# A change to a kernel

A Trainium2 kernel in Tile. Each change is traced through the code before it is run; then its result is given, and at the end why.

## The inputs

From the reference program:

~~~python
kernel_name = 'mk_recurrent_d2_jaxref_r4_2f8faf'
~~~

The reference program's inputs, by name, type and shape:

~~~text
L0_attn_x: float32 [2, 2048, 256]
L0_attn_qkv_w: float32 [256, 768]
L0_attn_qkv_b: float32 [768]
L0_attn_rq_w: float32 [256, 64]
L0_attn_rq_b: float32 [64]
L0_attn_rkv_w: float32 [256, 128]
L0_attn_rkv_b: float32 [128]
L0_attn_rout_w: float32 [64, 256]
L0_attn_rout_b: float32 [256]
L0_attn_out_w: float32 [256, 256]
L0_attn_out_b: float32 [256]
L0_attn_gl_w: float32 [16, 1]
L0_attn_gr_w: float32 [16, 1]
L0_ffn_Wr: float32 [8, 256]
L0_ffn_W1: float32 [8, 256, 1024]
L0_ffn_b1: float32 [8, 1024]
L0_ffn_Wo: float32 [1024, 256]
L0_ffn_bo: float32 [256]
L0_ffn_gamma: float32 [256]
L0_ffn_beta: float32 [256]
L1_attn_ln1_g: float32 [256]
L1_attn_ln1_b: float32 [256]
L1_attn_w_qkv: float32 [256, 768]
L1_attn_b_qkv: float32 [768]
L1_attn_w_out: float32 [256, 256]
L1_attn_b_out: float32 [256]
L1_attn_ln2_g: float32 [256]
L1_attn_ln2_b: float32 [256]
L1_attn_w1: float32 [256, 1024]
L1_attn_b1: float32 [1024]
L1_attn_w2: float32 [1024, 256]
L1_attn_b2: float32 [256]
L1_ffn_wqkv: float32 [2, 256, 1536]
L1_ffn_q_scale: float32 [2, 64]
L1_ffn_k_scale: float32 [2, 64]
L1_ffn_wo: float32 [2, 512, 256]
L1_ffn_ln_g: float32 [2, 256]
L1_ffn_ln_b: float32 [2, 256]
L1_ffn_w1: float32 [2, 256, 1364]
L1_ffn_b1: float32 [2, 1364]
L1_ffn_w2: float32 [2, 682, 256]
L1_ffn_b2: float32 [2, 256]
~~~

## The kernel

This version passes the check below. Parts that the changes do not touch are left out, as marked.

~~~python
from contextlib import ExitStack
import concourse.bass as bass
import concourse.tile as tile
from concourse import mybir
from concourse._compat import with_exitstack
F32 = mybir.dt.float32
AF = mybir.ActivationFunctionType
ALU = mybir.AluOpType
AX = mybir.AxisListType
P = 128
B, S, D = 2, 2048, 256
NT = B * S // P
TPB = S // P
GT = 4
GW = GT * P
NG = NT // GT
GPB = NG // B
E, FF = 8, 1024
I32 = mybir.dt.int32
FT = NT + E - 1
DH, INNER, HID = 64, 512, 682
HC = 6
BIG = 1e30
CAP = 1e29
# ... lines 25 to 36 stand in the diff
    cst = sb(const, [P, io["cst"].shape[1]], "cst")
    nc.sync.dma_start(cst, io["cst"])
    ident = cst[:, 0:128]
    mask_a = cst[:, 128:320], cst[:, 320:512]
    mask_c, mask_d, mask_lat = cst[:, 512:640], cst[:, 640:832], cst[:, 832:960]
    desc = cst[:, 960:968]
    before = cst[:, 968:1096]
    starts = cst[:, 1096 : 1096 + NT]
    places = cst[:, 1096 + NT : 1096 + NT + FT]
    cols = sb(const, io["cols"].shape, "cols")
    nc.sync.dma_start(cols, io["cols"])
    nhalf = sb(const, [P, 16], "nhalf")
# ... lines 49 to 55 stand in the diff
        else:
# ... lines 57 to 62 stand in the diff
        for i, pieces in enumerate(tiles):
            st = sb(pool, [P, 2, 6], "ln_st", 2)
            for j, piece in enumerate(pieces):
                nc.vector.bn_stats(st[:, j, :], piece)
            nc.vector.bn_aggr(mv[:, i, :], st[:, 0 : len(pieces), :].rearrange("p a b -> p (a b)"))
        rs = sb(pool, [P, GT], "ln_rs", 3)
        nc.gpsimd.tensor_scalar(rs[:, 0:n], mv[:, 0:n, 1], eps, 1.0, ALU.add, ALU.mult)
        nc.gpsimd.tensor_tensor(rs[:, 0:n], rs[:, 0:n], nhalf[:, 0:n], ALU.pow)
        return mv, rs
    def normalize(out, in_, mv, rs, i):
        nc.vector.tensor_scalar(out, in_, mv[:, i, 0:1], rs[:, i : i + 1], ALU.subtract, ALU.mult)
    def transposed(out, tiles, scale=None, shift=None):
        for c in range(2):
            tp = bank("tp")
            for t in range(GT):
                nc.tensor.transpose(tp[:, t * P : (t + 1) * P], tiles(t, c), ident)
            if scale is None:
                copy(c, out[:, c, :], tp)
            elif c:
# ... lines 82 to 87 stand in the diff
        def push(self, weigh, collect):
            got = weigh()
            self.flush()
            self.last = lambda: collect(got)
        def flush(self):
            if self.last is not None:
                last, self.last = self.last, None
                last()
    def soften(pr, sc, mask, mn):
        nc.vector.tensor_tensor_reduce(pr, sc, mask, 1.0, CAP, ALU.add, ALU.min, mn)
    def weigh16(pool, q, kT, bi, nk, mask, strips, zs, blk):
        banks = [bank("s") for _ in strips]
        k0 = P + 64 * (bi - nk + 1)
        for v in range(2):
            for sc, s in zip(banks, strips):
                nc.tensor.matmul(
                    sc[:, 192 * v : 192 * v + 64 * nk],
                    lhsT=q[32 * s : 32 * s + 32, v, bi, :, :].rearrange("p e q -> p (e q)"),
                    rhs=kT[32 * s : 32 * s + 32, v, k0 : k0 + 64 * nk],
# ... lines 107 to 109 left out
        prs = []
# ... lines 111 to 128 left out
    def turned(pool, prs):
        pts = []
        for pr in prs:
            nk = pr.shape[1]
            tp = bank("tp")
            for k in range(nk):
                nc.tensor.transpose(
                    tp[:, k * P : (k + 1) * P], pr[:, k, :, :].rearrange("p v j -> p (v j)"), ident
                )
            pt = sb(pool, [P, nk, P], "pt", 4)
            copies[0] += 1
            copy(copies[0], pt.rearrange("p k q -> p (k q)"), tp[:, 0 : nk * P])
            pts.append(pt)
        return pts
    def collect16(pool, prs, strips, acc, blk, nk, vs):
        pts = turned(pool, prs)
# ... lines 145 to 156 left out
    def divided(pool, acc, zs, guard):
# ... lines 158 to 163 left out
        tp = bank("tp").rearrange("p (v b n) -> p v b n", v=2, b=2)
# ... lines 165 to 197 left out
        mm = bank("s")[:, 0 : 2 * P].rearrange("p (b n) -> p b n", b=2)
# ... lines 199 to 218 left out
    def project_out(pool, o, w):
        tp = bank("tp")
        for b in range(2):
            nc.tensor.transpose(tp[:, b * P : (b + 1) * P], o[:, b, :], ident)
        oT = sb(pool, [P, 2, 2, 64], "oT")
        nc.scalar.copy(oT.rearrange("p e b q -> p b e q"), tp[:, 0 : 2 * P].rearrange("p (b e q) -> p b e q", b=2, e=2))
        mm = bank("s")[:, 0:D]
        for e in range(2):
            nc.tensor.matmul(
                mm, lhsT=oT[:, e, :, :].rearrange("p b q -> p (b q)"), rhs=w[:, e, :], start=(e == 0), stop=(e == 1)
            )
        return mm
    def load_halves(pool, name):
        n = io[name].shape[-1]
# ... lines 233 to 236 left out
    def load_rows(pool, name):
        t = sb(pool, [P, io[name].shape[-1]], name, 1)
        nc.sync.dma_start(t, io[name].to_broadcast([P, io[name].shape[-1]]))
        return t
    xin = io["L0_attn_x"].rearrange("b (n p) d -> p (b n) d", p=P)
# ... lines 242 to 247 stand in the diff
    Wo = sb(l0, [P, FF // P, D], "Wo")
    xsort = dram.tile([FT * P, D], F32, name="xsort")
    ysort = dram.tile([FT * P, D], F32, name="ysort")
    wr = sb(l0, [P, 2, E], "wr")
    nc.sync.dma_start(wr, io["WrT"].rearrange("(k p) e -> p k e", p=P))
    bo_ = load_rows(l0, "rows_b")
    bo, gamma, beta = (bo_[:, 256 * i : 256 * (i + 1)] for i in range(3))
    def prep(g):
        xg = xn[:, g * GT : (g + 1) * GT, :]
        nc.sync.dma_start(xg, xin[:, g * GT : (g + 1) * GT, :])
        mv, rs = ln_stats(l0, [[xg[:, t, :]] for t in range(GT)], 1e-5)
        for t in range(GT):
            normalize(xg[:, t, :], xg[:, t, :], mv, rs, t)
        xT = xTa[:, :, g * GW : (g + 1) * GW]
        transposed(xT, lambda t, c: xg[:, t, c * P : (c + 1) * P])
        lg = bank("s")[:, 0 : GT * E].rearrange("p (t e) -> p t e", t=GT)
# ... lines 264 to 275 left out
    def route():
# ... lines 277 to 281 left out
        total = bank("s")[:, 0 : NT * E]
        nc.tensor.matmul(total, lhsT=ones, rhs=flat, start=True, stop=True)
# ... lines 284 to 297 left out
        tiles = sb(l0, [P, E], "tiles")
# ... lines 299 to 311 left out
        at = sb(l0, [P, NT], "at")
# ... lines 313 to 327 left out
    def expert_input(i, exi):
        e = nc.sync.value_load(exi[0:1, i : i + 1], min_val=0, max_val=E - 1)
        w = sb(pm, [P, 2 * FF + FF // P], "w1", 3)
        nc.sync.dma_start(w, io["W1b"][bass.ds(e, 1), :, :].rearrange("o p n -> p (o n)"))
        xs = sb(pm, [P, D], "xs", 3)
        nc.sync.dma_start(xs, xsort[i * P : (i + 1) * P, :])
        tp = bank("tp")
# ... lines 335 to 360 left out
        mm = bank("acc")
# ... lines 362 to 366 left out
    def combine(g, ati):
# ... lines 368 to 370 left out
        for t in range(GT):
            y = sb(pm, [P, D], "yt", 4)
            nc.gpsimd.indirect_dma_start(
                y, None, ysort, bass.IndirectOffsetOnAxis(ap=ati[:, g * GT + t : g * GT + t + 1], axis=0)
# ... lines 375 to 377 left out
        mv, rs = ln_stats(l0, [[xb[:, t, :]] for t in range(GT)], 1e-12)
        for t in range(GT):
            y = xb[:, t, :]
            normalize(y, y, mv, rs, t)
            nc.vector.tensor_tensor(y, y, gamma, ALU.mult)
            nc.vector.tensor_tensor(y, y, beta, ALU.add)
        nc.scalar.activation(xb, xb, AF.Silu)
# ... lines 385 to 390 stand in the diff
    ):
        zero = sb(wa, [P, D], "zero")
        nc.vector.memset(zero, 0.0)
        prep(0)
        wqkv = sb(wa, [P, 2, 3 * D], "wqkv")
        nc.sync.dma_start(wqkv, io["L0_attn_qkv_w"].rearrange("(k p) n -> p k n", p=P))
# ... lines 397 to 410 left out
        nc.vector.tensor_scalar(brq[:, 0:1], cc("a_brq", p=64), cc("even", p=64), None, ALU.mult)
# ... lines 412 to 417 left out
        pipe = Pipe()
        kT = v_prev = pooled = rk = None
        for g in range(NG):
            gi = g % GPB
            xT = xTa[:, :, g * GW : (g + 1) * GW]
            q = sb(pa, [P, 2, 2 * GT, 2, 64], "q", 2)
            k_prev, kT = kT, sb(pa, [P, 2, P + GW], "kT")
# ... lines 425 to 466 left out
            for t in range(GT):
                n = gi * GT + t
                v_cur = project_v(pa, xT, wqkv, bv, t)
                acc = [None, None]
                def start(acc=acc):
                    if acc[0] is None:
                        acc[:] = sums()
                    return acc
                zs = sb(pa, [P, 2, 2, 4], "zs", 3)
                for blk in range(2):
                    b = 2 * n + blk
                    nk = min(3, b + 1)
                    keys = [(v_prev, 0), (v_prev, 1), (v_cur, 0), (v_cur, 1)][blk : blk + 3][3 - nk :]
                    vs = [vt[:, h, :] for vt, h in keys]
                    for strips in ((0, 1), (2, 3)):
                        pipe.push(
# ... lines 483 to 485 left out
                            lambda prs, strips=strips, blk=blk, nk=nk, vs=vs, start=start: collect16(
# ... lines 487 to 489 left out
                def weigh_latent(t=t, n=n, rq=rq, rk=rk):
# ... lines 491 to 503 left out
                    for v in range(2):
                        for blk in range(2):
                            at = 64 - 2 * (2 * n + blk)
# ... lines 507 to 575 left out
                v_prev = v_cur
        pipe.flush()
    pm = l0_ctx.enter_context(tc.tile_pool(name="pm", bufs=1, side="right"))
    ahead = expert_input(0, exi)
    last = None
    for i in range(FT):
        it = expert_first(*ahead)
        if i + 1 < FT:
            ahead = expert_input(i + 1, exi)
# ... lines 585 to 588 left out
    wd = ctx.enter_context(tc.tile_pool(name="wd", bufs=1, side="left"))
    def load_wd(l):
        wqkv = sb(wd, [P, 2, 3 * INNER], "d_wqkv")
# ... lines 592 to 594 left out
        w1 = sb(wd, [P, 2, 2, HC * P], "d_w1")
# ... lines 596 to 598 left out
        w2 = sb(wd, [P, HC, D], "d_w2")
# ... lines 600 to 606 left out
    gres = ctx.enter_context(tc.tile_pool(name="gres", bufs=1, side="right"))
    G = sb(gres, [P, NT, D], "G")
    with tc.tile_pool(name="pd", bufs=2, side="left") as pd:
        base = sb(pd, [P, TPB, 4, 32], "base", 1)
        nc.sync.dma_start(base, io["rot"].rearrange("(n p) a d -> p n a d", p=P))
        def shift(x, xs, xs_next):
            h = x[:, :, P:D]
            nc.sync.dma_start(xs[1:113, :, :], h[0:112, :, :])
            nc.sync.dma_start(xs[113:128, :, :], h[112:127, :, :])
            nc.sync.dma_start(xs[0:1, 1:GT, :], h[127:128, 0 : GT - 1, :])
            if xs_next is not None:
                nc.sync.dma_start(xs_next[0:1, 0, :], h[127:128, GT - 1, :])
        for l in range(2):
            wqkv, wo, w1, w2 = wd0 if l == 0 else load_wd(1)
            rows = sb(pd, [P, D + 128], "rows_d", 1)
            nc.sync.dma_start(rows, io["rows_d"][l : l + 1, :].to_broadcast([P, D + 128]))
            b2 = rows[:, 0:D]
            w = rows[:, D : D + 128].rearrange("p (a h d) -> p a h d", a=2, h=2)
            rw = sb(pd, [P, 4, 2, 32], "rw", 1)
# ... lines 626 to 630 left out
            def weigh64(qT, kT, blk, nk):
                banks = [bank("s") for _ in range(2)]
                k0 = P + 64 * (blk - nk + 1)
                for w in range(2):
                    for e in range(2):
                        for u in range(2):
                            nc.tensor.matmul(
                                banks[u][64 * e : 64 * e + 64, 192 * w : 192 * w + 64 * nk],
                                lhsT=qT[head64(u), 2 * w + e, 64 * blk : 64 * blk + 64],
                                rhs=kT[head64(u), 2 * w + e, k0 : k0 + 64 * nk],
                                start=True,
                                stop=True,
                            )
                prs = []
                for sc in banks:
                    pr = sb(pd, [P, nk, 2, 64], "pr", 4)
                    mn = sb(pd, [P, 2], "mn", 6)
                    for w in range(2):
                        soften(
                            pr[:, :, w, :],
                            sc[:, 192 * w : 192 * w + 64 * nk].rearrange("p (k j) -> p k j", j=64),
                            mask_d[:, 192 - 64 * nk :].rearrange("p (k j) -> p k j", j=64),
                            mn[:, w : w + 1],
                        )
                    for w in range(2):
                        p = pr[:, :, w, :]
# ... lines 657 to 664 stand in the diff
                            for e in range(2):
                                nc.tensor.matmul(
                                    acc[w][64 * e : 64 * e + 64, blk, u, :],
                                    lhsT=pts[u][64 * w : 64 * w + 64, k, 64 * e : 64 * e + 64],
                                    rhs=vs[k][64 * w : 64 * w + 64, 2 * e + u, :],
# ... lines 670 to 723 stand in the diff
                        i = 2 * u + b
# ... lines 725 to 737 stand in the diff
                        mm[:, 0:D],
                        lhsT=oT[:, c // 2, c % 2, :, :].rearrange("p b q -> p (b q)"),
                        rhs=wo[:, c, :],
# ... lines 741 to 859 stand in the diff
        nc.sync.dma_start(cw_out, io["c_out_w"].rearrange("(k p) n -> p k n", p=P))
        w1 = sb(wd, [P, 2, 4 * D], "d_w1")
        nc.sync.dma_start(w1, io["L1_attn_w1"].rearrange("(k p) n -> p k n", p=P))
        w2 = sb(wd, [P, 8, D], "d_w2")
        nc.sync.dma_start(w2, io["L1_attn_w2"].rearrange("(k p) n -> p k n", p=P))
    with tc.tile_pool(name="pc", bufs=2, side="left") as pc:
        rows = load_rows(pc, "rows_c")
        bout, b2 = rows[:, 0:256], rows[:, 256:512]
        bv = load_halves(pc, "halves_c")
        bq = masked_biases(pc, "c_bq")
# ... lines 870 to 877 stand in the diff
                normalize(h2[:, t, :], y[:, t, :], mv, rs, t)
            h2T = sb(pc, [P, 2, GW], "h2T", 1)
            transposed(h2T, lambda t, c: h2[:, t, c * P : (c + 1) * P], "c_ln2_g", "c_ln2_b")
            m1 = sb(pc, [P, 8, GW], "m1", 1)
            for c in range(8):
                mm = bank("s")
                for k in range(2):
                    nc.tensor.matmul(
                        mm, lhsT=w1[:, k, c * P : (c + 1) * P], rhs=h2T[:, k, :], start=(k == 0), stop=(k == 1)
                    )
                nc.scalar.activation(m1[:, c, :], mm, AF.Gelu, bias=cc("c_b1", c))
            out = sb(pc, [P, GT, D], "out", 1)
            for t in range(GT):
                nc.gpsimd.tensor_tensor(y[:, t, :], y[:, t, :], b2, ALU.add)
                mm = bank("s")
                for c in range(8):
                    nc.tensor.matmul(
                        mm[:, 0:D], lhsT=m1[:, c, t * P : (t + 1) * P], rhs=w2[:, c, :], start=(c == 0), stop=(c == 7)
                    )
                nc.vector.tensor_tensor(out[:, t, :], mm[:, 0:D], y[:, t, :], ALU.add)
                nc.gpsimd.tensor_tensor(out[:, t, :], out[:, t, :], G[:, g * GT + t, :], ALU.mult)
                nc.gpsimd.tensor_tensor(out[:, t, :], out[:, t, :], rg[:, t, :], ALU.add)
            nc.sync.dma_start(yout[:, g * GT : (g + 1) * GT, :], out)
        pipe = Pipe()
# ... lines 902 to 908 stand in the diff
                normalize(x[:, t, :], rg[:, t, :], mv, rs, t)
            h = sb(pc, [P, GT, D], "h", 2)
            mv, rs = ln_stats(pc, [[x[:, t, :]] for t in range(GT)], 1e-5)
            for t in range(GT):
                normalize(h[:, t, :], x[:, t, :], mv, rs, t)
            hT = sb(pc, [P, 2, GW], "hT", 1)
            transposed(hT, lambda t, c: h[:, t, c * P : (c + 1) * P], "c_ln1_g", "c_ln1_b")
            q = sb(pc, [P, 2, 2 * GT, 2, 64], "q", 2)
            k_prev, kT = kT, sb(pc, [P, 2, P + GW], "kT")
            if gi:
                nc.gpsimd.tensor_copy(kT[:, :, 64:P], k_prev[:, :, GW + 64 :])
            else:
                nc.gpsimd.memset(kT[:, :, 64:P], 0.0)
                v_prev = zero_v
            project_qk(hT, cw_qkv, q, kT, bq, "c_bk")
            y = sb(pc, [P, GT, D], "y", 2)
            for t in range(GT):
                nc.gpsimd.tensor_tensor(x[:, t, :], x[:, t, :], bout, ALU.add)
                v_cur = project_v(pc, hT, cw_qkv, bv, t)
                acc = [None, None]
                def start(acc=acc):
                    if acc[0] is None:
# ... lines 931 to 942 stand in the diff
                        def collect(prs, strips=strips, blk=blk, vs=vs, start=start, finish=finish):
                            acc = start()
                            collect16(pc, prs, strips, acc, blk, 2, vs)
                            if blk and strips[0]:
                                finish(acc)
                        pipe.push(
                            lambda q=q, kT=kT, bi=2 * t + blk, strips=strips, zs=zs, blk=blk: weigh16(
                                pc, q, kT, bi, 2, mask_c, strips, zs, blk
                            ),
                            collect,
                        )
                v_prev = v_cur
        pipe.flush()
def _constants():
# ... lines 957 to 974 left out
    base = (half + f(0.4 * DH)) / f(1.4 * DH)
    power = (t - f(S // 2)) / f(64.0)
    scale = base[None, :] ** power[:, None]
# ... lines 978 to 985 left out
def _layout(a):
# ... lines 987 to 989 left out
    w1 = a["L0_ffn_W1"].reshape(E, 2, P, FF).transpose(0, 2, 1, 3).reshape(E, P, 2 * FF)
# ... lines 991 to 993 left out
    w1 = np.zeros((2, D, 2, HC * P), np.float32)
    w1[..., :HID] = a["L1_ffn_w1"].reshape(2, D, 2, HID)
    d["d_w1"] = w1.reshape(2, D, 2 * HC * P)
    w2 = np.zeros((2, HC * P, D), np.float32)
# ... lines 998 to 1067 left out
~~~

## The check

Each version is built for the chip and then run in the instruction-level simulator with its race detector on. The run must end, and the outputs must be finite and agree with the reference within bounds. A version can fail by a data race, a semaphore race, a deadlock, NaN or inf, wrong values, a read of memory that it has not written, or a refusal by the build. The simulator fills memory that was never written with NaN and refuses most reads of bytes that still belong to an earlier tile. Tile gives a tile its slot at its first write; tiles of one tag take their slots in the order in which the code first writes them, while other ready work may be reordered; a deadlock over slots is found when the kernel is built.

## Change 1, to the kernel above

~~~diff
--- before.py
+++ after.py
@@ -25,12 +25,12 @@
 @with_exitstack
 def kernel_body(ctx: ExitStack, tc: tile.TileContext, io: dict, col: dict):
     nc = tc.nc
+    ordered = {e.engine for e in (nc.tensor, nc.vector, nc.scalar, nc.gpsimd)}
     PS = bass.MemoryType.PSUM
     def sb(pool, shape, tag, bufs=None):
         kw = {} if bufs is None else {"bufs": bufs}
         return pool.tile(list(shape), F32, name=tag, tag=tag, **kw)
     const = ctx.enter_context(tc.tile_pool(name="const", bufs=1, side="left"))
-    res = ctx.enter_context(tc.tile_pool(name="res", bufs=1, side="left"))
     ps = ctx.enter_context(tc.tile_pool(name="ps", bufs=2, space=PS))
     def bank(tag):
         return ps.tile([P, 512], F32, name=tag, tag=tag, bufs=4 if tag == "s" else 2)
@@ -49,7 +49,8 @@
     nc.vector.memset(nhalf, -0.5)
     def cc(name, i=0, p=P):
         return cols[0:p, col[name] + i : col[name] + i + 1]
-    R = sb(res, [P, NT, D], "R")
+    rmem = ctx.enter_context(tc.tile_pool(name="rmem", bufs=1, space=bass.MemoryType.DRAM))
+    rows_r = rmem.tile([B * S, D], F32, name="rows_r").rearrange("(n p) d -> p n d", p=P)
     def copy(i, out, in_):
         if i % 2:
             nc.scalar.copy(out, in_)
@@ -57,6 +58,15 @@
             nc.vector.tensor_copy(out, in_)
     def bc(ap, axis, shape):
         return ap.unsqueeze(axis).to_broadcast(list(shape))
+    def ln_moments(pool, mv, i, pieces):
+        st = sb(pool, [P, 2, 6], "ln_st", 2)
+        for j, piece in enumerate(pieces):
+            nc.vector.bn_stats(st[:, j, :], piece)
+        nc.vector.bn_aggr(mv[:, i, :], st[:, 0 : len(pieces), :].rearrange("p a b -> p (a b)"))
+    def ln_rsqrt(rs, mv, eps):
+        n = mv.shape[1]
+        nc.gpsimd.tensor_scalar(rs, mv[:, :, 1], eps, 1.0, ALU.add, ALU.mult)
+        nc.gpsimd.tensor_tensor(rs, rs, nhalf[:, 0:n], ALU.pow)
     def ln_stats(pool, tiles, eps):
         n = len(tiles)
         mv = sb(pool, [P, GT, 2], "ln_mv", 3)
@@ -82,6 +92,15 @@
                 nc.scalar.activation(out[:, c, :], tp, AF.Identity, bias=cc(shift, c), scale=cc(scale, c))
             else:
                 nc.vector.tensor_scalar(out[:, c, :], tp, cc(scale, c), cc(shift, c), ALU.mult, ALU.add)
+    def in_turn(*lanes):
+        order = []
+        for i, (a, b, lane) in enumerate(lanes):
+            total, at = sum(w for w, _ in lane), 0.0
+            for w, do in lane:
+                order.append((a + (b - a) * (at + w / 2) / total, i, len(order), do))
+                at += w
+        for _, _, _, do in sorted(order, key=lambda x: x[:3]):
+            do()
     class Pipe:
         def __init__(self):
             self.last = None
@@ -242,6 +261,7 @@
     l0_ctx = ExitStack()
     l0 = l0_ctx.enter_context(tc.tile_pool(name="l0", bufs=1, side="right"))
     dram = l0_ctx.enter_context(tc.tile_pool(name="dram", bufs=1, space=bass.MemoryType.DRAM))
+    R = sb(l0, [P, NT, D], "R")
     xn = sb(l0, [P, NT, D], "xn")
     xTa = sb(l0, [P, 2, B * S], "xTa")
     oh = sb(l0, [P, NT, E], "oh")
@@ -385,6 +405,7 @@
         rg = R[:, g * GT : (g + 1) * GT, :]
         nc.vector.tensor_tensor(rg, rg, xb, ALU.mult)
         nc.vector.tensor_tensor(rg, rg, x, ALU.add)
+        nc.sync.dma_start(rows_r[:, g * GT : (g + 1) * GT, :], rg)
     with (
         tc.tile_pool(name="wa", bufs=1, side="left") as wa,
         tc.tile_pool(name="pa", bufs=2, side="left") as pa,
@@ -657,8 +678,7 @@
                         nc.scalar.activation(p, p, AF.Exp, bias=mn[:, w : w + 1], scale=-1.0)
                     prs.append(pr)
                 return prs
-            def collect64(prs, acc, blk, vs):
-                pts = turned(pd, prs)
+            def collect64(pts, acc, blk, vs):
                 for u in range(2):
                     for k in range(len(vs)):
                         for w in range(2):
@@ -670,54 +690,167 @@
                                     start=(k == 0),
                                     stop=(k == len(vs) - 1),
                                 )
-            shifted = [None, None]
-            pipe = Pipe()
-            def feed_forward(g, x1):
-                gg = G[:, g * GT : (g + 1) * GT, :]
-                more = g % GPB < GPB - 1
-                xs = shifted[1]
-                shifted[1] = sb(pd, [P, GT, P], "xs_b") if more else None
-                shift(x1, xs, shifted[1])
-                mv, rs = ln_stats(pd, [[x1[:, t, 0:P], xs[:, t, :]] for t in range(GT)], 1e-5)
-                h2 = sb(pd, [P, GT, P], "h2", 1)
-                for t in range(GT):
-                    normalize(h2[:, t, :], x1[:, t, 0:P], mv, rs, t)
-                    normalize(xs[:, t, :], xs[:, t, :], mv, rs, t)
-                h2T = sb(pd, [P, 2, GW], "h2T", 1)
-                transposed(h2T, lambda t, c: xs[:, t, :] if c else h2[:, t, :], f"d_lg{l}", f"d_lb{l}")
-                u = sb(pd, [P, HC, GW], "u", 1)
-                for c in range(HC):
-                    ga = []
-                    for a in (1, 0):
-                        mm = bank("s")
+            shifted = {}
+            heads, x1s, tiles, scores, turns, accs, outs = {}, {}, {}, {}, {}, {}, {}
+            def shifted_rows(what, g):
+                if (what, g) not in shifted:
+                    xs = shifted[what, g] = sb(pd, [P, GT, P], what)
+                    if g % GPB == 0:
+                        nc.gpsimd.memset(xs[0:1, 0, :], 0.0)
+                return shifted[what, g]
+            def shift_group(what, g, x):
+                xs = shifted_rows(what, g)
+                shift(x, xs, shifted_rows(what, g + 1) if g % GPB < GPB - 1 else None)
+            def head(g):
+                x = G[:, g * GT : (g + 1) * GT, :]
+                lane = []
+                if l == 0:
+                    mv = sb(pd, [P, GT, 2], "h_mv", 2)
+                    rs = sb(pd, [P, GT], "h_rs", 2)
+                    lane.append((0.1, lambda: nc.sync.dma_start(x, rows_r[:, g * GT : (g + 1) * GT, :])))
+                    lane.append((2, lambda: None))
+                    for t in range(GT):
+                        lane.append((1, lambda t=t: ln_moments(pd, mv, t, [x[:, t, :]])))
+                    lane.append((1, lambda: ln_rsqrt(rs, mv, 1e-5)))
+                    lane.append((1, lambda: None))
+                    for t in range(GT):
+                        lane.append((1, lambda t=t: normalize(x[:, t, :], x[:, t, :], mv, rs, t)))
+                lane.append((0.1, lambda: shift_group("xs_a", g, x)))
+                def turn(c):
+                    if g not in heads:
+                        heads[g] = sb(pd, [P, 2, GW], "hT")
+                    tp = bank("tp")
+                    for t in range(GT):
+                        nc.tensor.transpose(
+                            tp[:, t * P : (t + 1) * P], shifted["xs_a", g][:, t, :] if c else x[:, t, 0:P], ident
+                        )
+                    copy(c, heads[g][:, c, :], tp)
+                lane.append((1, lambda: turn(0)))
+                lane.append((2, lambda: None))
+                lane.append((1, lambda: turn(1)))
+                return lane
+            def prepare(n):
+                g, t = n // GT, n % GT
+                d = {}
+                def begin():
+                    d["tab"] = tab = sb(pd, [P, 4, 2, 32], "tab")
+                    nc.gpsimd.tensor_tensor(tab, bc(base[:, n % TPB, :, :], 2, [P, 4, 2, 32]), rw, ALU.mult)
+                    d["qk"] = sb(pd, [P, 2, 8, DH], "scr", 5)
+                def project(j):
+                    mm = bank("s")
+                    for k in range(2):
+                        nc.tensor.matmul(
+                            mm,
+                            lhsT=heads[g][:, k, t * P : (t + 1) * P],
+                            rhs=wqkv[:, k, j * INNER : (j + 1) * INNER],
+                            start=(k == 0),
+                            stop=(k == 1),
+                        )
+                    copy(j + 1, d["qk"][:, j, :, :], mm.rearrange("p (h d) -> p h d", h=8))
+                def values():
+                    v = d["v"] = sb(pd, [P, 2, 4, DH + 1], "v", 4)
+                    nc.gpsimd.memset(v[:, :, :, DH : DH + 1], 1.0)
+                    mm = bank("s").rearrange("p (b n) -> p b n", b=2)
+                    for b in range(2):
                         for k in range(2):
-                            nc.tensor.matmul(
-                                mm, lhsT=w1[:, k, a, c * P : (c + 1) * P], rhs=h2T[:, k, :], start=(k == 0), stop=(k == 1)
-                            )
-                        ga.append(mm)
-                    ge = sb(pd, [P, GW], "ge")
-                    nc.scalar.activation(ge, ga[0], AF.Gelu, bias=cc(f"d_b1g{l}", c))
-                    nc.vector.scalar_tensor_tensor(u[:, c, :], ga[1], cc(f"d_b1a{l}", c), ge, ALU.add, ALU.mult)
-                for t in range(GT):
-                    nc.gpsimd.tensor_tensor(x1[:, t, :], x1[:, t, :], b2, ALU.add)
-                    mm = bank("s")
-                    for c in range(HC):
-                        nc.tensor.matmul(
-                            mm[:, 0:D], lhsT=u[:, c, t * P : (t + 1) * P], rhs=w2[:, c, :], start=(c == 0), stop=(c == HC - 1)
+                            for w in range(2):
+                                nc.tensor.matmul(
+                                    mm[64 * w : 64 * w + 64, b, :],
+                                    lhsT=heads[g][:, k, t * P + 64 * b : t * P + 64 * b + 64],
+                                    rhs=wqkv[:, k, 2 * INNER + 256 * w : 2 * INNER + 256 * w + 256],
+                                    start=(k == 0),
+                                    stop=(k == 1),
+                                )
+                    nc.scalar.copy(v[:, :, :, 0:DH], mm.rearrange("p b (h d) -> p b h d", h=4))
+                def square():
+                    d["sq"] = sb(pd, [P, 2, 8, DH], "scr", 5)
+                    nc.scalar.activation(d["sq"], d["qk"], AF.Square)
+                def cross(hf):
+                    if not hf:
+                        d["r2"] = sb(pd, [P, 2, 8, DH], "scr", 5)
+                    nc.gpsimd.tensor_tensor(
+                        d["r2"][:, :, :, 32 * hf : 32 * hf + 32],
+                        d["qk"][:, :, :, 32 - 32 * hf : 64 - 32 * hf],
+                        bc(d["tab"][:, 2:4, hf, :], 2, [P, 2, 8, 32]),
+                        ALU.mult,
+                    )
+                def lengths():
+                    inv = d["inv"] = sb(pd, [P, 2, 8], "inv")
+                    nc.vector.tensor_reduce(inv, d["sq"], AX.X, ALU.add)
+                    nc.vector.tensor_scalar(inv, inv, 1e-24, None, ALU.max)
+                    nc.gpsimd.tensor_tensor(
+                        inv.rearrange("p a h -> p (a h)"), inv.rearrange("p a h -> p (a h)"), nhalf, ALU.pow
+                    )
+                def straight():
+                    nc.vector.tensor_tensor(
+                        d["sq"],
+                        d["qk"],
+                        bc(d["tab"][:, 0:2, :, :].rearrange("p a h d -> p a (h d)"), 2, [P, 2, 8, DH]),
+                        ALU.mult,
+                    )
+                def join():
+                    nc.vector.tensor_tensor(d["sq"], d["sq"], d["r2"], ALU.add)
+                def scale():
+                    nc.vector.tensor_tensor(d["sq"], d["sq"], bc(d["inv"], 3, [P, 2, 8, DH]), ALU.mult)
+                def turn(j):
+                    if j:
+                        dst = d["kT"] = sb(pd, [P, 4, 2 * P], "kT", 3)
+                        if n % TPB:
+                            nc.gpsimd.tensor_copy(dst[:, :, 0:P], tiles[n - 1]["kT"][:, :, P:])
+                        dst = dst[:, :, P:]
+                    else:
+                        dst = d["qT"] = sb(pd, [P, 4, P], "qT", 3)
+                    tp = bank("tp")
+                    for c in range(4):
+                        nc.tensor.transpose(
+                            tp[:, c * P : (c + 1) * P],
+                            d["sq"][:, j, 2 * c : 2 * c + 2, :].rearrange("p h d -> p (h d)"),
+                            ident,
                         )
-                    nc.vector.tensor_tensor(gg[:, t, :], mm[:, 0:D], x1[:, t, :], ALU.add)
-                if l == 1:
-                    nc.scalar.activation(gg, gg, AF.Silu)
-            def attended(g, t, x, x1, acc):
+                    copy(j, dst, tp.rearrange("p (c q) -> p c q", c=4))
+                    tiles[n] = d
+                return [
+                    (0.5, begin),
+                    (2, lambda: project(0)),
+                    (2, lambda: project(1)),
+                    (1, square),
+                    (1, lambda: cross(0)),
+                    (1, lengths),
+                    (2, values),
+                    (1, lambda: cross(1)),
+                    (1, straight),
+                    (1, join),
+                    (1, scale),
+                    (1, lambda: None),
+                    (1, lambda: turn(0)),
+                    (1, lambda: turn(1)),
+                ]
+            def score(i):
+                n, blk = i // 2, i % 2
+                scores[i] = weigh64(tiles[n]["qT"], tiles[n]["kT"], blk, min(3, i % (2 * TPB) + 1))
+            def turn_weights(i):
+                turns[i] = turned(pd, scores.pop(i))
+            def sum_block(i):
+                n, blk = i // 2, i % 2
+                if not blk:
+                    accs[n] = [
+                        bank("acc")[:, 0 : 4 * (DH + 1)].rearrange("p (b u d) -> p b u d", b=2, u=2) for _ in range(2)
+                    ]
+                keys = [(m, b) for m in (n - 1, n) for b in range(2)][blk : blk + 3][3 - min(3, i % (2 * TPB) + 1) :]
+                collect64(turns.pop(i), accs[n], blk, [tiles[m]["v"][:, b, :, :] for m, b in keys])
+            def divide(n):
+                acc = accs.pop(n)
                 rz = sb(pd, [P, 2, 2, 2], "rz")
                 for w in range(2):
                     nc.vector.tensor_copy(rz[:, w, :, :], acc[w][:, :, :, DH])
                 nc.vector.reciprocal(rz, rz)
-                o = sb(pd, [P, 2, 2, 2, DH], "o", 1)
+                o = outs[n] = sb(pd, [P, 2, 2, 2, DH], "o")
                 for w in range(2):
                     nc.vector.tensor_tensor(
                         o[:, :, :, w, :], acc[w][:, :, :, 0:DH], bc(rz[:, w, :, :], 3, [P, 2, 2, DH]), ALU.mult
                     )
+            def turn_out(n):
+                o = outs[n]
                 tp = bank("tp")
                 for u in range(2):
                     for b in range(2):
@@ -725,13 +858,16 @@
                         nc.tensor.transpose(
                             tp[:, i * P : (i + 1) * P], o[:, b, u, :, :].rearrange("p w d -> p (w d)"), ident
                         )
-                oT = sb(pd, [P, 2, 2, 2, 64], "oT", 1)
+                oT = outs[n] = sb(pd, [P, 2, 2, 2, 64], "oT")
                 for u in range(2):
                     copy(
                         u,
                         oT[:, u, :, :, :].rearrange("p e b q -> p b e q"),
                         tp[:, u * 256 : (u + 1) * 256].rearrange("p (b e q) -> p b e q", b=2, e=2),
                     )
+            def project_tile(n):
+                g, t = n // GT, n % GT
+                oT = outs.pop(n)
                 mm = bank("s")
                 for c in range(4):
                     nc.tensor.matmul(
@@ -741,119 +877,106 @@
                         start=(c == 0),
                         stop=(c == 3),
                     )
-                nc.vector.tensor_tensor(x1[:, t, :], mm[:, 0:D], x[:, t, :], ALU.add)
-                if t == GT - 1:
-                    feed_forward(g, x1)
-            kT = v_cur = None
-            for g in range(NG):
-                gi = g % GPB
-                gg = G[:, g * GT : (g + 1) * GT, :]
-                x = gg
-                if l == 0:
-                    rg = R[:, g * GT : (g + 1) * GT, :]
-                    mv, rs = ln_stats(pd, [[rg[:, t, :]] for t in range(GT)], 1e-5)
+                if g not in x1s:
+                    x1s[g] = sb(pd, [P, GT, D], "x1")
+                nc.vector.tensor_tensor(x1s[g][:, t, :], mm[:, 0:D], G[:, n, :], ALU.add)
+            def finish(n):
+                return [(0.5, lambda: divide(n)), (0.5, lambda: turn_out(n)), (1, lambda: project_tile(n))]
+            def attention(g):
+                lane = []
+                for i in range(2 * GT * g, 2 * GT * (g + 1)):
+                    done = finish(i // 2 - 1) if i % 2 == 0 and i else []
+                    lane.append((1, lambda i=i: turn_weights(i)))
+                    lane += done[0:1]
+                    if i + 1 < 2 * NT:
+                        lane.append((1, lambda i=i: score(i + 1)))
+                    lane += done[1:2]
+                    lane.append((1, lambda i=i: sum_block(i)))
+                    lane += done[2:3]
+                return lane
+            def forward(g):
+                d = {}
+                def begin():
+                    d["x1"] = x1s.pop(g)
+                    shift_group("xs_b", g, d["x1"])
+                    d["mv"] = sb(pd, [P, GT, 2], "f_mv", 2)
+                    d["rs"] = sb(pd, [P, GT], "f_rs", 2)
+                    d["h2"] = sb(pd, [P, GT, P], "h2", 1)
+                    d["h2T"] = sb(pd, [P, 2, GW], "h2T", 1)
+                def moments(t):
+                    ln_moments(pd, d["mv"], t, [d["x1"][:, t, 0:P], shifted["xs_b", g][:, t, :]])
+                def norm(t):
+                    xs = shifted["xs_b", g]
+                    normalize(d["h2"][:, t, :], d["x1"][:, t, 0:P], d["mv"], d["rs"], t)
+                    normalize(xs[:, t, :], xs[:, t, :], d["mv"], d["rs"], t)
+                def turn(c):
+                    tp = bank("tp")
                     for t in range(GT):
-                        normalize(x[:, t, :], rg[:, t, :], mv, rs, t)
-                if gi == 0:
-                    pipe.flush()
-                    shifted = [sb(pd, [P, GT, P], "xs_a"), sb(pd, [P, GT, P], "xs_b")]
-                    for xs in shifted:
-                        nc.gpsimd.memset(xs[0:1, 0, :], 0.0)
-                xs = shifted[0]
-                shifted[0] = sb(pd, [P, GT, P], "xs_a") if gi < GPB - 1 else None
-                shift(x, xs, shifted[0])
-                hT = sb(pd, [P, 2, GW], "hT", 1)
-                transposed(hT, lambda t, c: xs[:, t, :] if c else x[:, t, 0:P])
-                x1 = sb(pd, [P, GT, D], "x1")
-                def prepare(t, n=gi * GT):
-                    tab = sb(pd, [P, 4, 2, 32], "tab")
-                    nc.gpsimd.tensor_tensor(tab, bc(base[:, n + t, :, :], 2, [P, 4, 2, 32]), rw, ALU.mult)
-                    qk = sb(pd, [P, 2, 8, DH], "scr", 3)
-                    v = sb(pd, [P, 2, 4, DH + 1], "v", 3)
-                    nc.gpsimd.memset(v[:, :, :, DH : DH + 1], 1.0)
-                    for j in (0, 1):
-                        mm = bank("s")
-                        for k in range(2):
-                            nc.tensor.matmul(
-                                mm,
-                                lhsT=hT[:, k, t * P : (t + 1) * P],
-                                rhs=wqkv[:, k, j * INNER : (j + 1) * INNER],
-                                start=(k == 0),
-                                stop=(k == 1),
-                            )
-                        copy(j + 1, qk[:, j, :, :], mm.rearrange("p (h d) -> p h d", h=8))
-                    mm = bank("s").rearrange("p (b n) -> p b n", b=2)
-                    for b in range(2):
-                        for k in range(2):
-                            for w in range(2):
+                        nc.tensor.transpose(
+                            tp[:, t * P : (t + 1) * P], shifted["xs_b", g][:, t, :] if c else d["h2"][:, t, :], ident
+                        )
+                    out = d["h2T"][:, c, :]
+                    if c:
+                        nc.scalar.activation(out, tp, AF.Identity, bias=cc(f"d_lb{l}", c), scale=cc(f"d_lg{l}", c))
+                    else:
+                        nc.vector.tensor_scalar(out, tp, cc(f"d_lg{l}", c), cc(f"d_lb{l}", c), ALU.mult, ALU.add)
+                def widen(cs):
+                    if "u" not in d:
+                        d["u"] = sb(pd, [P, HC, GW], "u", 1)
+                    for c in cs:
+                        ga = []
+                        for a in (1, 0):
+                            mm = bank("s")
+                            for k in range(2):
                                 nc.tensor.matmul(
-                                    mm[64 * w : 64 * w + 64, b, :],
-                                    lhsT=hT[:, k, t * P + 64 * b : t * P + 64 * b + 64],
-                                    rhs=wqkv[:, k, 2 * INNER + 256 * w : 2 * INNER + 256 * w + 256],
+                                    mm,
+                                    lhsT=w1[:, k, a, c * P : (c + 1) * P],
+                                    rhs=d["h2T"][:, k, :],
                                     start=(k == 0),
                                     stop=(k == 1),
                                 )
-                    nc.scalar.copy(v[:, :, :, 0:DH], mm.rearrange("p b (h d) -> p b h d", h=4))
-                    sq = sb(pd, [P, 2, 8, DH], "scr", 3)
-                    nc.scalar.activation(sq, qk, AF.Square)
-                    inv = sb(pd, [P, 2, 8], "inv")
-                    nc.vector.tensor_reduce(inv, sq, AX.X, ALU.add)
-                    nc.vector.tensor_scalar(inv, inv, 1e-24, None, ALU.max)
-                    nc.gpsimd.tensor_tensor(
-                        inv.rearrange("p a h -> p (a h)"), inv.rearrange("p a h -> p (a h)"), nhalf, ALU.pow
-                    )
-                    nc.vector.tensor_tensor(qk, qk, bc(inv, 3, [P, 2, 8, DH]), ALU.mult)
-                    r2 = sb(pd, [P, 2, 8, DH], "scr", 3)
-                    for hf in range(2):
-                        nc.gpsimd.tensor_tensor(
-                            r2[:, :, :, 32 * hf : 32 * hf + 32],
-                            qk[:, :, :, 32 - 32 * hf : 64 - 32 * hf],
-                            bc(tab[:, 2:4, hf, :], 2, [P, 2, 8, 32]),
-                            ALU.mult,
+                            ga.append(mm)
+                        ge = sb(pd, [P, GW], "ge")
+                        nc.scalar.activation(ge, ga[0], AF.Gelu, bias=cc(f"d_b1g{l}", c))
+                        nc.vector.scalar_tensor_tensor(d["u"][:, c, :], ga[1], cc(f"d_b1a{l}", c), ge, ALU.add, ALU.mult)
+                def narrow(t):
+                    nc.gpsimd.tensor_tensor(d["x1"][:, t, :], d["x1"][:, t, :], b2, ALU.add)
+                    mm = bank("s")
+                    for c in range(HC):
+                        nc.tensor.matmul(
+                            mm[:, 0:D],
+                            lhsT=d["u"][:, c, t * P : (t + 1) * P],
+                            rhs=w2[:, c, :],
+                            start=(c == 0),
+                            stop=(c == HC - 1),
                         )
-                    nc.vector.tensor_tensor(
-                        qk, qk, bc(tab[:, 0:2, :, :].rearrange("p a h d -> p a (h d)"), 2, [P, 2, 8, DH]), ALU.mult
-                    )
-                    nc.vector.tensor_tensor(qk, qk, r2, ALU.add)
-                    return qk, v
-                ahead = prepare(0)
-                for t in range(GT):
-                    n = gi * GT + t
-                    v_prev = v_cur
-                    qk, v_cur = ahead
-                    qT = sb(pd, [P, 4, P], "qT")
-                    k_prev, kT = kT, sb(pd, [P, 4, 2 * P], "kT", 2)
-                    if n:
-                        nc.gpsimd.tensor_copy(kT[:, :, 0:P], k_prev[:, :, P:])
-                    for j, dst in ((0, qT), (1, kT[:, :, P:])):
-                        tp = bank("tp")
-                        for c in range(4):
-                            nc.tensor.transpose(
-                                tp[:, c * P : (c + 1) * P],
-                                qk[:, j, 2 * c : 2 * c + 2, :].rearrange("p h d -> p (h d)"),
-                                ident,
-                            )
-                        copy(j, dst, tp.rearrange("p (c q) -> p c q", c=4))
-                    if t + 1 < GT:
-                        ahead = prepare(t + 1)
-                    acc = []
-                    def start(acc=acc):
-                        if not acc:
-                            acc += [
-                                bank("acc")[:, 0 : 4 * (DH + 1)].rearrange("p (b u d) -> p b u d", b=2, u=2)
-                                for _ in range(2)
-                            ]
-                        return acc
-                    for blk in range(2):
-                        nk = min(3, 2 * n + blk + 1)
-                        keys = [(v_prev, 0), (v_prev, 1), (v_cur, 0), (v_cur, 1)][blk : blk + 3][3 - nk :]
-                        def collect(prs, g=g, t=t, x=x, x1=x1, blk=blk, keys=keys, start=start):
-                            acc = start()
-                            collect64(prs, acc, blk, [vt[:, b, :, :] for vt, b in keys])
-                            if blk:
-                                attended(g, t, x, x1, acc)
-                        pipe.push(lambda qT=qT, kT=kT, blk=blk, nk=nk: weigh64(qT, kT, blk, nk), collect)
-            pipe.flush()
+                    nc.vector.tensor_tensor(G[:, g * GT + t, :], mm[:, 0:D], d["x1"][:, t, :], ALU.add)
+                lane = [(0.1, begin), (3, lambda: None)]
+                lane += [(0.7, lambda t=t: moments(t)) for t in range(GT)]
+                lane += [(1, lambda: ln_rsqrt(d["rs"], d["mv"], 1e-5)), (0.5, lambda: None)]
+                lane += [(0.7, lambda t=t: norm(t)) for t in range(GT)]
+                lane += [(0.7, lambda c=c: turn(c)) for c in range(2)] + [(0.5, lambda: None)]
+                lane += [(5, lambda: widen(range(0, 3))), (5, lambda: widen(range(3, 6)))]
+                lane += [(2.5, lambda t=t: narrow(t)) for t in range(GT)]
+                if l == 1:
+                    gg = G[:, g * GT : (g + 1) * GT, :]
+                    lane.append((0.5, lambda: nc.scalar.activation(gg, gg, AF.Silu)))
+                return lane
+            with tc.manual_schedule(engines=ordered):
+                in_turn((0, 1, head(0)))
+                in_turn((0, 1, prepare(0)), (0.4, 1, prepare(1)))
+                score(0)
+                for g in range(NG):
+                    lanes = [(0, 1, attention(g))]
+                    ahead = [unit for n in range(GT * g + 2, min(GT * g + GT + 2, NT)) for unit in prepare(n)]
+                    lanes.append((0, 1 if g < NG - 1 else 0.5, ahead))
+                    if g < NG - 1:
+                        lanes.append((0, 0.45, head(g + 1)))
+                    if g:
+                        lanes.append((0.17, 1, forward(g - 1)))
+                    in_turn(*lanes)
+                in_turn((0, 1, finish(NT - 1)))
+                in_turn((0, 1, forward(NG - 1)))
         cw_qkv = sb(wd, [P, 2, 3 * D], "d_wqkv")
         nc.sync.dma_start(cw_qkv, io["L1_attn_w_qkv"].rearrange("(k p) n -> p k n", p=P))
         cw_out = sb(wd, [P, 2, D], "d_wo")
@@ -870,8 +993,7 @@
         zero_v = sb(pc, [P, 2, P], "zero_v", 1)
         nc.vector.memset(zero_v, 0.0)
         yout = io["out"].rearrange("b (n p) d -> p (b n) d", p=P)
-        def feed_forward(g, y):
-            rg = R[:, g * GT : (g + 1) * GT, :]
+        def feed_forward(g, y, rg):
             mv, rs = ln_stats(pc, [[y[:, t, :]] for t in range(GT)], 1e-5)
             h2 = sb(pc, [P, GT, D], "h", 2)
             for t in range(GT):
@@ -902,7 +1024,8 @@
         kT = v_prev = None
         for g in range(NG):
             gi = g % GPB
-            rg = R[:, g * GT : (g + 1) * GT, :]
+            rg = sb(pc, [P, GT, D], "rg")
+            nc.sync.dma_start(rg, rows_r[:, g * GT : (g + 1) * GT, :])
             x = sb(pc, [P, GT, D], "xn")
             mv, rs = ln_stats(pc, [[rg[:, t, :]] for t in range(GT)], 1e-5)
             for t in range(GT):
@@ -931,12 +1054,12 @@
                         acc[:] = sums()
                     return acc
                 zs = sb(pc, [P, 2, 2, 4], "zs", 3)
-                def finish(acc, g=g, t=t, x=x, y=y, zs=zs):
+                def finish(acc, g=g, t=t, x=x, y=y, zs=zs, rg=rg):
                     o = divided(pc, acc, zs, False)
                     mm = project_out(pc, o.rearrange("p b v s d -> p b (v s d)"), cw_out)
                     nc.vector.tensor_tensor(y[:, t, :], mm, x[:, t, :], ALU.add)
                     if t == GT - 1:
-                        feed_forward(g, y)
+                        feed_forward(g, y, rg)
                 for blk in range(2):
                     vs = [vt[:, h, :] for vt, h in ((v_prev, 1), (v_cur, 0), (v_cur, 1))[blk : blk + 2]]
                     for strips in ((0, 1), (2, 3)):
~~~

### Trace

1. Hunks in order.
- `ordered` set of four compute engines; pool `res` removed.
- `R` leaves `res`; new DRAM pool `rmem` with `rows_r` [4096, 256], viewed as `p n d`.
- Helpers `ln_moments` (tag `ln_st`, 2) and `ln_rsqrt` (gpsimd).
- `in_turn`, which merges lanes by position.
- `R` becomes a 32 KiB tile of `l0`, side right.
- `combine` stores `rg` to `rows_r`.
- `collect64` takes `pts` already transposed.
- The large hunks: the `pd` layer becomes units. Tags: `scr` 5, `v` 4, `kT` 3, `qT` 3, `hT` 2, `o`/`oT` 2, `x1` 2, `xs_a`/`xs_b` 2, `h_mv`, `h_rs`, `f_mv`, `f_rs`, under `tc.manual_schedule(engines=ordered)`.
- `pc`: tag `rg` (2), loaded from `rows_r`, passed to `feed_forward`.

2. Does `R` still cover its readers? `combine` ends with `nc.sync.dma_start(rows_r[:, g * GT : ...], rg)` after the two DVE updates. Later readers are the load into `x` in `head` when `l == 0` and the `rg` load in `pc`. Both go through the DRAM tile, so Tile sees the read-after-write. `feed_forward(g, y, rg)` reads `rg[:, t, :]`, and `finish` binds `rg=rg`. `rg` of group g+1 takes the slot of g-1, whose feed-forward is emitted at the first push of group g. Covered.

3. Space. During `l0` the 32 KiB only changes side. In `pd` the 32 KiB leaves with `l0` (its close is in unprinted lines). Growth: `scr` 2 x 4096, `kT` 4096, `qT` 2048, `v` 2080, `o` 2048, `oT` 2048, `hT` 4096, about 24 KiB plus small statistics. `pc` adds 2 x 4 KiB. Both stay below what was removed.

4. Arithmetic. Formerly qk was multiplied by `inv` before rotation. Now `straight` writes `sq = qk*tab`, `join` adds `r2`, `scale` multiplies by `inv`. Rotation is linear, so the result agrees. `straight` overwrites `sq` after `lengths` has reduced it, both on VectorE, and tracked as a write-after-read. `cross` uses only SBUF operands on gpsimd, which is legal.

5. Positions in `prepare`: the weights sum to 16.5. Mid positions: p0 .091, p1 .212, square .303, cross0 .364, lengths .424, values .515, cross1 .606, straight .667, join .727, scale .788, turns .909 and .970. The first call merges `prepare(0)` at 0..1 with `prepare(1)` at 0.4..1: p0 .455, p1 .527, square .582, cross0 .618, lengths .655, straight .800, turns .945 and .982.

6. Are five `scr` slots enough there? First writes: qk0, sq0, r2_0, qk1, sq1, then r2_1 at .618. The sixth needs qk0's slot, but qk0 is last read by `straight` of tile 0 at .667, later in the code. Is this a cycle? The waiting instruction is on gpsimd. The release needs gpsimd's cross1 of tile 0 (.606, ahead on that queue) and VectorE's `straight`. Ahead of that on VectorE stand p1's copy for tile 1 (.527) and the reduce and max of `lengths` for tile 1 (.655). Those need `square` of tile 1 on ScalarE, which needs qk1 from PE, ScalarE and VectorE. None needs a gpsimd instruction behind the blocked one: the `pow` of tile 1 is behind it, but only `scale` of tile 1 reads that. So with per-engine order VectorE runs on, frees qk0 and gpsimd continues. An ordering across all four engines together would close a cycle; the printed argument names a set of engines, and the rule of `manual_schedule` is not printed.

7. Steady `scr`: `ahead` concatenates the prepares, so three tiles are live at a time and none is allocated ahead of a needed release.

8. Is each `score` after its `turn`? An attention lane for g >= 1 weighs 32 (even i: 5, odd i: 3). `score(8g+4)` is at 14.5/32 = .453; `prepare(4g+2)` ends at .2425. `score(8g+6)` .703 against .4925; `score(8g+8)` .953 against .7425. Last group, total 31: .468 against .2425, .726 against .4925. Group 0, total 30, shifts these to 12.5/30 = .417, .683, .95; still later.

9. `prepare(4g+4)` reads `heads[g+1]` from .523; `head(g+1)` ends by .45. Its `hT` slot belonged to g-1, whose last reader, `prepare(4g-1)`, ran in the previous group.

10. Slot lives in `v`: `values(4g+2+k)` at (k+.515)/4 takes v(4g+k-2), last read by the second block of tile 4g+k-1 at (8k-.5)/32. For k=1: .379 against .234. Last group: .379 against 7.5/31 = .242. `kT`(4g+2+k) takes kT(4g+k-1), whose last score is earlier than k/4; in the last group kT(4g+3) at .485 needs kT(4g), scored in the first block. `qT` follows the same pattern. Releases precede.

11. Batch boundary, n = 16: the lower half of `kT` is not copied. `i % 32 = 0` gives nk 1 and `k0 = 128`; the next block gives nk 2 and again `k0 = 128`. The unwritten half is never read, and tile 17 copies only `[:, :, P:]`. `keys` then slices to tile 16 alone. For n = 1 the copy from tile 0's `kT` comes at .982, after .970.

12. `acc`: two banks. At i = 2n `divide(n-1)` is emitted before `sum_block(2n)`, so the banks are read out first. Accumulation groups for each (blk, u) run k to the end before the next u starts, and row halves w go to different banks. The Trainium skill warns that a second open `first_mm` in one bank and quadrant spoils the first; here they close in turn. `s`: four, at most two held inside one unit. `pt` 4 and `pr` 4: two per block, consumed before the next pair.

13. `x1s`: the last `project_tile` of group g-1 stands in group g at 4.5/32 = .141 (.145 in the last group); `forward(g-1)` starts after .17. `narrow` writes G of group g-1 only after those residual reads. `xs_a`/`xs_b` of g+1 take the slot of g-1, already consumed; row 0 comes from the previous group's DMA, or from the memset when `g % GPB == 0`. Every row is written before the reading transposes.

14. Layer 1's `head` reads G after layer 0's last `forward`, and omits the load. Lambdas bind t, c and i, or live inside per-tile functions, so late binding does not bite.

15. Forecast: no certain fault was found. The riskiest access is the sixth `scr` first write in the opening merge; it is released by VectorE's `straight` of tile 0, which waits for nothing behind the blocked gpsimd instruction. The next risk is a deadlock, should the schedule order the engines jointly. The version is expected to pass.

Verdict before the run: it passes the check (chance of passing: 77 in 100).

### Result

The version passed the check. It also gave the right result on a Trainium2 chip.

## Why change 1 passed

A near version read memory that it had not written, or went out of bounds:

~~~text
RuntimeError: Attempt to read data for sbuf tensor x1_17808 (id: 2417) accessed memory that's potentially conflicting with
  - x1_15940 (line 32, id: 2183)
~~~

From that version to this one:

~~~diff
--- before.py
+++ after.py
@@ -974,5 +974,5 @@
                         lanes.append((0, 0.45, head(g + 1)))
                     if g:
-                        lanes.append((0.14, 1, forward(g - 1)))
+                        lanes.append((0.17, 1, forward(g - 1)))
                     in_turn(*lanes)
                 in_turn((0, 1, finish(NT - 1)))
~~~

The tight place here is the handover of `x1` from `project_tile` to `forward`. `in_turn` emits units by mid position alone. In groups 1 to 6 the last `project_tile` of group g-1 stands at 4.5/32 = .1406. The last group has no final `score`, so its lane weighs 31 and that unit moves to 4.5/31 = .1452.

In layer 0 `forward` weighs 32.1. With `(0.17, 1, forward(g - 1))` its `begin` stands near .1713, after both positions, so `x1s.pop(g)` takes a tile whose four rows of tiles are all written.

With 0.14, `begin` stands near .1413: after .1406, but before .1452. In the last group it would pop the tile with t = 3 unwritten. `shift_group` would then read t = 3, and the late `project_tile`, finding `if g not in x1s`, would open a fresh `x1`.

The message fits: `x1_17808` was read where bytes may still belong to `x1_15940`. The two versions differ only in that number. The message names neither group nor reader; the last group and `shift` are likely. The rule that a pop precedes a write by emission order comes from the code, and the refused read from the message.

The trace in hindsight. Step 13 decided it: it computed .141 and .145 and set them against .17, the very margin the near version lost. It did not follow what an earlier pop would do, and step 15 named the `scr` slot as the riskiest access instead.

Step 10 is false in one number: "kT(4g+3) at .485". With two tiles over 0 to 0.5, its copy stands at (1 + .970)/4 = .4925, as step 8 has it. The conclusion stands.

Step 6 left open how `manual_schedule` orders the engines, whose rule is not printed; step 3 rested partly on the unprinted close of `l0`. The passing build and run settle both for this version: no slot deadlock and no lack of space. The chip run separately gave the right result.

To carry over. When units are merged by fractional position and hand a tile over through a dictionary that recreates a missing entry, compute the producer's last position and the consumer's first in every group, above all in a last group whose lane weight differs.
